# A change to a kernel

A Trainium2 kernel in raw Bass. Each change is traced through the code before it is run; then its result is given, and at the end why.

## The inputs

From the reference program:

~~~python
kernel_name = 'mk_rec_standalone_d1_rec_r8_0dc4d7'
~~~

The reference program's inputs, by name, type and shape:

~~~text
r_x_idx: int32 [2048, 26]
L0_rec_embed_table: float32 [26, 12500, 16]
L0_rec_w1_table: float32 [26, 12500]
L0_rec_w1_bias: float32 [1]
L0_rec_mlp_w1: float32 [416, 400]
L0_rec_mlp_b1: float32 [400]
L0_rec_mlp_w2: float32 [400, 400]
L0_rec_mlp_b2: float32 [400]
L0_rec_mlp_w3: float32 [400, 1]
L0_rec_mlp_b3: float32 [1]
L0_rec_cin_w0: float32 [128, 26, 26]
L0_rec_cin_w1: float32 [128, 128, 26]
L0_rec_cin_w2: float32 [128, 128, 26]
L0_rec_lin_w: float32 [384, 1]
L0_rec_lin_b: float32 [1]
~~~

## The kernel

This version passes the check below. Parts that the changes do not touch are left out, as marked.

~~~python
from contextlib import ExitStack
import numpy as np
import concourse.bass as bass
from concourse import mybir
F32 = mybir.dt.float32
F32R = mybir.dt.float32r
I32 = mybir.dt.int32
ALU = mybir.AluOpType
ACT = mybir.ActivationFunctionType
AX = mybir.AxisListType
P = 128
BANK = 512
QUAD = BANK // P
GROUPS = (9, 9, 8)
LOOKS = 4
FIRST_LOOK = 3
LEAD = 2
COLS = 98
WIDE = 26
SHARES = 4
def look_tables():
    rows = np.arange(P)[:, None] + P * np.arange(SHARES)[None, :]
    return rows.astype(np.float32), np.broadcast_to(np.arange(WIDE, dtype=np.float32), (P, WIDE))
def pair_tables(f_all, one, low, lin_row):
    first = [sum(GROUPS[:g]) for g in range(3)]
    within = [(first[g] + i, first[g] + j) for g in range(3) for i in range(GROUPS[g]) for j in range(i, GROUPS[g])]
    cross = [(first[g] + i, first[h] + j) for g, h in ((0, 1), (0, 2), (1, 2))
             for i in range(GROUPS[g]) for j in range(GROUPS[h])]
    nw = len(within)
    place = {p: n for n, p in enumerate(within)}
    columns = within + [None, cross[-1]] + cross[:-1] + [(x,) for x in range(f_all)]
    pick = np.zeros((P, 2, len(columns)), np.float32)
    for e in range(2):
        for c, pair in enumerate(columns):
            if pair is None:
                pick[one, e, c] = 1.0
            else:
                for x in pair:
                    pick[f_all * e + x, e, c] = 1.0
# ... lines 40 to 68 left out
def deepfm_cin_kernel(nc, x_idx, rows, w1_bias, mlp_w1, mlp_b1, mlp_w2, mlp_b2, mlp_w3, mlp_b3,
                      cin_w0, cin_w1, cin_w2, lin_w, lin_b, out):
    N, F = x_idx.shape
    R = rows.shape[1]
    D = R - 1
    V = rows.shape[0] // F
    K = cin_w0.shape[0]
    H = mlp_w1.shape[1]
    T = N // P
    HALF = F // 2
    N1, N2, N3 = GROUPS
    F2, F3 = N1, N1 + N2
    NW = sum(n * (n + 1) // 2 for n in GROUPS)
    ROW1 = NW
    NROW = NW + 1
    ORD = [N1 * N1, N2 * N2, N3 * N3]
    X12, X13, X23 = N1 * N2, N1 * N3, N2 * N3
    NX_ = X12 + X13 + X23
    WO = [0, ORD[0], ORD[0] + ORD[1]]
    XO = sum(ORD)
    LINO = XO + NX_
    NCOL = LINO + F
    NC = 3
    LIN = 96
    CK = [P, P, LIN + F]
    NQ = 4
    NU = NQ * NC
    NX = 2
    NPROD = NX + NU
    RING = 3
    C8 = D // 2
    XR = 2 * F
    ONE = XR
    LO = 64
    XK = LO + XR
    HR = H - 3 * P
    REST = LO + HR + 1
    HALF_P = P // 2
    LAST = V - COLS * (P - 1)
    YCOL = BANK - T
    assert COLS * P >= V > COLS * (P - 1) and WIDE * SHARES >= COLS and WIDE * R <= YCOL and K * F <= 2 * COLS * R
    assert K == P and XR < LO and NROW < P and NX_ - P - 1 == LIN and D == 16 and N % P == 0 and F == sum(GROUPS) and X12 <= P
    with ExitStack() as ctx:
        def sb(name, shape, dt=F32):
            return ctx.enter_context(nc.sbuf_tensor(name, shape, dt))
        def psum(name):
            return ctx.enter_context(nc.psum_tensor(name, [P, BANK], F32))
        def sem(name):
            return ctx.enter_context(nc.semaphore(name))
        BLOCKS = (("y12", 0, 0, WO[1], True, N2, N1, N2),
# ... lines 119 to 130 left out
        EMB = 4
        emb = [sb(f"emb{t}", [P, F, R]) for t in range(EMB)]
        by_pos = sb("by_pos", [P, D, F])
        xt = [sb(f"xt{b}", [P, C8, P], F32R) for b in range(2)]
        x32 = [sb(f"x32_{b}", [XK, 4, P]) for b in range(2)]
# ... lines 136 to 138 left out
        left = room_a[:, 0:2 * BANK].rearrange("p (q n) -> p q n", q=2)
# ... lines 140 to 159 left out
        LW = COLS * R
# ... lines 161 to 222 left out
        y_dram = [nc.dram_tensor(f"y{n}_scratch", (BLOCKS[n][5] * GROUPS[BLOCKS[n][1]] * BLOCKS[n][6] * BLOCKS[n][7],),
                                 F32).ap() for n in range(len(BLOCKS))]
        yl_dram = nc.dram_tensor("yl_scratch", (F, 2 * NX_), F32).ap()
        key_dram = nc.dram_tensor("key_scratch", (T * LOOKS, P), F32).ap()
        ps_s = [psum(f"ps_s{c}") for c in range(RING)]
# ... lines 228 to 234 left out
        m1_zeroed, const_ready, moved_zeroed = sem("m1_zeroed"), sem("const_ready"), sem("moved_zeroed")
        w2_in, w1_in, w0_in = [sem(f"w2_in{h}") for h in range(2)], sem("w1_in"), sem("w0_in")
        lin_in, m1_in, m2_in, small_in = sem("lin_in"), sem("m1_in"), sem("m2_in"), sem("small_in")
        m_done, m_copied, b_done, b_copied = sem("m_done"), sem("m_copied"), sem("b_done"), sem("b_copied")
# ... lines 239 to 248 left out
        m1_hi_ready, m2_hi_ready = sem("m1_hi_ready"), sem("m2_hi_ready")
        m1_lo_ready, m2_lo_ready, bias_ready = sem("m1_lo_ready"), sem("m2_lo_ready"), sem("bias_ready")
        look_zeroed, look_in, look_step = sem("look_zeroed"), [sem(f"look_in{i}") for i in range(LOOKS)], sem("look_step")
        look_hi_ready, look_lo_ready = sem("look_hi_ready"), sem("look_lo_ready")
        keys_out, keys_copied, keys_stored = sem("keys_out"), sem("keys_copied"), sem("keys_stored")
        keys_in = [sem(f"keys_in{b}") for b in range(2)]
        one_hot_ready, rows_out = sem("one_hot_ready"), sem("rows_out")
        look_masked, looked = sem("look_masked"), sem("looked")
        gathered = [sem(f"gathered{t}") for t in range(T)]
        by_pos_ready = sem("by_pos_ready")
        filled = sem("filled")
        hi_ready = sem("hi_ready")
        lo_ready = sem("lo_ready")
        quad_done, q_bank_free = sem("quad_done"), sem("q_bank_free")
        third_done, prod_ready, y_done = sem("third_done"), sem("prod_ready"), sem("y_done")
        tri_prod, tri_added, prod_added, folds = sem("tri_prod"), sem("tri_added"), sem("prod_added"), sem("folds")
        h1_zeroed = sem("h1_zeroed")
        h1_done, h1_ready, h1t_done = sem("h1_done"), sem("h1_ready"), sem("h1t_done")
        h1t_hi_ready, h1t_lo_ready = sem("h1t_hi_ready"), sem("h1t_lo_ready")
        h2_done, mlp_done, row_sums = sem("h2_done"), sem("mlp_done"), sem("row_sums")
        partial_ready, y_ready, out_stored = sem("partial_ready"), sem("y_ready"), sem("out_stored")
        def by_row_ps(n):
            return (ps_mlp, ps_y)[n // 4][:, n % 4 * P:(n % 4 + 1) * P]
        def x_no(t, h):
            return NPROD * t + h
        def s_no(t, u):
            return NPROD * t + NX + u
        def looks(t):
            return LOOKS if FIRST_LOOK <= t < T else 0
        def look_no(t, i):
            return LOOKS * (t - FIRST_LOOK) + i
        def looked_during(t):
            return LOOKS * max(0, min(t + LEAD, T - 1) - FIRST_LOOK + 1)
        LOOK_SPLIT = {3: 0, 5: 1, 7: 2, 9: 3}
        KEYS = {4: 0, 7: 1, 9: 2, 11: 3}
        ROWS = {3: 0, 6: 1, 8: 2, 11: 3}
        PICKED = {6: 0, 9: 1, 11: 2}
        CONSTS = 16
        MOVES = [3 + 2, 2 + 2, 1 + 2]
        block = ctx.enter_context(nc.Block())
        def leave(eng, n):
            name, g, c0, col, ab, n_b, n_c, n_d = BLOCKS[n]
            n_a, here = GROUPS[g], {"y12": y12, "y13": y13, "y23": y23}[name]
            run = n_c * n_d
            order = [[run, n_a], [n_a * run, n_b]] if ab else [[run, n_b * n_a]]
            eng.dma_start(bass.AP(y_dram[n].tensor, y_dram[n].offset, order + [[1, run]]),
                          here[:, c0:c0 + run]).then_inc(y_stored[n], 16)
        def move(eng, n):
            name, g, c0, col, ab, n_b, n_c, n_d = BLOCKS[n]
            n_a = GROUPS[g]
            eng.wait_ge(y_stored[n], 16)
            eng.dma_start(moved[0:n_a * n_c, g, col:col + n_b * n_d].rearrange("p (b d) -> p b d", d=n_d),
                          bass.AP(y_dram[n].tensor, y_dram[n].offset,
                                  [[n_d, n_a * n_c], [n_a * n_c * n_d, n_b], [1, n_d]])).then_inc(moved_in[g], 16)
        def move_lin(eng, g, col, n, row, offset, st_a):
            n_a = GROUPS[g]
            eng.dma_start(moved[0:n_a * n_a, g, LINO + col:LINO + col + n],
                          bass.AP(yl_dram.tensor, yl_dram.offset + row * 2 * NX_ + offset,
                                  [[st_a, n_a], [2 * NX_, n_a], [1, n]])).then_inc(moved_in[g], 16)
        @block.sync
        def _(sp):
            by_tile = x_idx.rearrange("(p t) f -> p t f", t=T)
            sp.dma_start(idx_raw[:, 0:1, :], by_tile[:, 0:1, :]).then_inc(idx0_in, 16)
            sp.dma_start(idx_raw[:, 1:T, :], by_tile[:, 1:T, :]).then_inc(idx_in, 16)
            for h in range(2):
                ls = slice(HALF_P * h, HALF_P * (h + 1))
                sp.dma_start(w2[0:HALF_P, ls], cin_w2[0:HALF_P, ls]).then_inc(w2_in[h], 16)
            sp.dma_start(w1[0:HALF_P], cin_w1[0:HALF_P]).then_inc(w1_in, 16)
            sp.dma_start(w0, cin_w0).then_inc(w0_in, 16)
            sp.dma_start(tables[:], tables_dram).then_inc(tables_in, 16)
            sp.dma_start(pick[:].rearrange("p e c -> p (e c)").bitcast(F32), pick_dram).then_inc(pick_in, 16)
            sp.wait_ge(m1_zeroed, 1)
            by_pair = mlp_w1.rearrange("(c k) h -> k c h", k=XR)
            sp.dma_start(m1_raw[0:XR, :, :], by_pair).then_inc(m1_in, 16)
            sp.dma_start(m1_raw[LO:XK, :, :], by_pair).then_inc(m1_in, 16)
            sp.dma_start(m1_raw[ONE:ONE + 1, C8 - 1, :], mlp_b1.rearrange("(o h) -> o h", o=1)).then_inc(m1_in, 16)
            for n, copies in enumerate((1, 1, 1, 2, 2, 3)):
# ... lines 326 to 337 left out
            W = 2 * NX_
# ... lines 339 to 361 left out
            for t in range(FIRST_LOOK, T):
                if t >= FIRST_LOOK + 2:
                    sp.wait_ge(one_hot_ready, look_no(t - 2, LOOKS))
                sp.dma_start(key_row[t % 2], key_dram[LOOKS * t:LOOKS * (t + 1), :].partition_broadcast(P)
                             ).then_inc(keys_in[t % 2], 16)
# ... lines 367 to 370 left out
        def _(pool):
            pool.iota(row_base[:], pattern=[[V, F]], base=0, channel_multiplier=0).then_inc(base_ready, 1)
            for t in range(T):
                if t < 2:
                    pool.wait_ge(ix_ready, t + 1)
                if t >= EMB:
                    pool.wait_ge(by_pos_ready, 2 * (t - EMB + 1))
                    pool.wait_ge(row_sums, t - EMB + 1)
                for f in range(F - looks(t)):
                    pool.indirect_dma_start(emb[t % EMB][:, f, :], None, rows,
                                            bass.IndirectOffsetOnAxis(row_ix[:, t, f:f + 1], 0)
                                            ).then_inc(gathered[t], 16)
        def within(mat, g, width):
            n, s = GROUPS[g], sum(GROUPS[:g])
            base = mat
            return bass.AP(base.tensor, base.offset + s * width + s, [list(base.ap)[0], [width, n], [1, n]])
        def across(mat, g, h, width, swapped=False):
            n, m = GROUPS[g], GROUPS[h]
            s, r = sum(GROUPS[:g]), sum(GROUPS[:h])
            off, st = (r * width + s, [[1, n], [width, m]]) if swapped else (s * width + r, [[width, n], [1, m]])
            return bass.AP(mat.tensor, mat.offset + off, [list(mat.ap)[0]] + st)
        ACROSS = ((0, 1, 0, X12), (0, 2, X12, X13), (1, 2, X12 + X13, X23))
        @block.scalar
        def _(act):
            for c in (2, 1, 0):
                act.dma_start(lin[:, c:c + 1], lin_w[c * K:(c + 1) * K, :]).then_inc(lin_in, 16)
            act.wait_ge(idx0_in, 16)
            for h in range(2):
                ls = slice(HALF_P * h, HALF_P * (h + 1))
                act.dma_start(w2[HALF_P:P, ls], cin_w2[HALF_P:P, ls]).then_inc(w2_in[h], 16)
            act.dma_start(w1[HALF_P:P], cin_w1[HALF_P:P]).then_inc(w1_in, 16)
            act.dma_start(w3_all[:], mlp_w3.rearrange("h o -> (o h)").partition_broadcast(P)).then_inc(small_in, 16)
            for c, v in enumerate((w1_bias, mlp_b3, lin_b)):
                act.dma_start(bias3[:, c:c + 1], v.partition_broadcast(P)).then_inc(small_in, 16)
            act.wait_ge(lin_in, 16 * 3)
            act.activation(m_lin2[:, F:F + 1], lin[:, 1:2], ACT.Copy).then_inc(m_copied, 1)
            act.wait_ge(m_done, 1)
            act.activation(m_lin2[:, 0:F], ps_y[:, 0:F], ACT.Copy).then_inc(m_copied, 1)
            act.wait_ge(w0_in, 16)
            for g in range(3):
                act.activation(ap_[:, WO[g]:WO[g] + ORD[g]].rearrange("p (i j) -> p i j", j=GROUPS[g]),
                               within(w0, g, F), ACT.Copy).then_inc(ap_ready, 1)
            def copy_by_position(t):
                act.wait_ge(gathered[t], 16 * (F - looks(t)))
                if looks(t):
                    act.wait_ge(looked, look_no(t, LOOKS))
                for h in range(2):
                    act.activation(by_pos[:, 8 * h:8 * h + 8, :],
                                   emb[t % EMB][:, :, 8 * h:8 * h + 8].rearrange("p f d -> p d f"),
                                   ACT.Copy).then_inc(by_pos_ready, 1)
            def x_high(t, h):
                act.wait_ge(filled, x_no(t, h) + 1)
                ps = ps_s[x_no(t, h) % RING][0:XR, :].rearrange("p (c n) -> p c n", c=4)
                act.activation(x32[t % 2][LO * h:LO * h + XR], ps, ACT.Copy)
                act.activation(xt[t % 2][0:XR, 4 * h:4 * h + 4, :], ps, ACT.Copy).then_inc(hi_ready, 1)
            def square(t, u):
                q, c = divmod(u, NC)
                ps, k = ps_s[s_no(t, u) % RING], (P, P, LIN)[c]
                act.wait_ge(filled, s_no(t, u) + 1)
                act.activation(z_hi[0:k, c, :], ps[0:k, :], ACT.Square)
                if c == 2:
                    act.activation(z_hi[LIN:LIN + F, c, :], ps[LIN:LIN + F, :], ACT.Copy)
                if c == 0:
                    if NQ * t + q >= 2:
                        act.wait_ge(prod_ready, NQ * t + q - 1)
                    act.activation(left[0:k, q % 2, :], ps[0:k, :], ACT.Square)
                act.activation(ps[0:k, :], ps[0:k, :], ACT.Square).then_inc(hi_ready, 1)
            def hidden1(t):
                act.wait_ge(h1_done, t + 1)
                if t == 0:
                    act.wait_ge(const_ready, CONSTS)
                act.activation(h1[:, 0:H], ps_mlp[:, 0:H], ACT.Relu)
                act.activation(h1[:, 3 * P + 32:3 * P + 96 - 32 + HR].rearrange("p (a b) -> p a b", b=HR)[:, 0:3:2, :],
                               ps_mlp[:, 3 * P:H].unsqueeze(1).to_broadcast([P, 2, HR]),
                               ACT.Relu).then_inc(h1_ready, 1)
            def hidden1_high(t):
                act.wait_ge(h1t_done, t + 1)
                act.activation(h1t_rest[:], ps_mlp[0:REST, 3 * P:BANK], ACT.Copy)
                act.activation(h1t_hi[:], ps_mlp[:, 0:3 * P].rearrange("p (c n) -> p c n", c=3),
                               ACT.Copy).then_inc(h1t_hi_ready, 1)
            def look_high(i):
                act.wait_ge(look_in[i], 48)
                act.activation(look_hi[i][:], look_raw[i][:], ACT.Copy).then_inc(look_hi_ready, 1)
            def second_high():
                act.wait_ge(m2_in, 16 * 6)
                act.activation(m2_hi[:], m2_raw[:, 0:3, :], ACT.Copy).then_inc(m2_hi_ready, 1)
                act.activation(m2_rest[:], m2_raw[0:REST, 3, :], ACT.Copy).then_inc(m2_hi_ready, 1)
            def tile(t):
                for u in range(NC, NU):
                    if u == NU - 1 and t + 1 < T:
                        copy_by_position(t + 1)
                    square(t, u)
                    if t == 0 and u in LOOK_SPLIT:
                        look_high(LOOK_SPLIT[u])
                    if t == 0 and u == 8:
                        second_high()
                    if u == 5:
                        hidden1(t)
                    if u == 7:
                        hidden1_high(t)
                    if u == 9:
                        act.activation(first_all[:], emb[t % EMB][:, :, D], ACT.Copy,
                                       accum_out=first[:, t:t + 1]).then_inc(row_sums, 1)
            def start_tile(t):
                x_high(t, 0)
                x_high(t, 1)
                for u in range(NC):
                    square(t, u)
            act.wait_ge(b_done, 1)
            for h in range(2):
                act.activation(b_a[:, HALF * h:HALF * (h + 1), :],
                               ps_q[h][:, 0:HALF * (F + 1)].rearrange("p (f g) -> p f g", g=F + 1),
                               ACT.Copy).then_inc(b_copied, 1)
            act.wait_ge(b_copied, 2)
            for g in range(3):
                act.activation(bp[:, WO[g]:WO[g] + ORD[g]].rearrange("p (i j) -> p i j", j=GROUPS[g]),
                               within(b_a, g, F + 1), ACT.Copy).then_inc(bp_ready, 1)
            act.activation(bp[:, LINO:NCOL], b_a[:, :, F], ACT.Copy).then_inc(bp_ready, 1)
            act.wait_ge(y_blocks, 1)
            act.activation(y12, ps_mlp[0:X12, 0:NX_], ACT.Copy).then_inc(y_copied, 1)
            act.wait_ge(y_blocks, 2)
            act.activation(y13, ps_y[0:X13, 0:X13 + X23], ACT.Copy).then_inc(y_copied, 1)
            act.activation(y23, ps_y[0:X23, X13 + X23:X13 + 2 * X23], ACT.Copy).then_inc(y_copied, 1)
            act.wait_ge(yl_block, 1)
            act.activation(yl, ps_s[2][0:F, 0:2 * NX_], ACT.Copy).then_inc(y_copied, 1)
            act.activation(t_own[:], ps_y[0:X12, BANK - N3:BANK], ACT.Copy).then_inc(t_copied, 1)
            act.wait_ge(keys_out, 1)
            act.activation(key_t[:], ps_s[0][0:T * LOOKS, 0:P], ACT.Copy).then_inc(keys_copied, 1)
            copy_by_position(0)
            act.wait_ge(moved_zeroed, 1)
            for n in range(3, 6):
                move(act, n)
            act.wait_ge(y_stored[6], 16)
            move_lin(act, 1, 0, N1, F2, NX_, N1)
            move_lin(act, 1, F3, N3, F2, X12 + X13, N3)
            move_lin(act, 2, 0, N1, F3, NX_ + X12, N1)
            move_lin(act, 2, F2, N2, F3, NX_ + X12 + X13, N2)
            x_high(0, 0)
            x_high(0, 1)
            act.wait_ge(m1_in, 16 * 3)
            act.activation(m1_hi[0:XK], m1_raw[0:XK], ACT.Copy).then_inc(m1_hi_ready, 1)
            act.wait_ge(by_row_done, 1)
            for n, k in enumerate(ORD + [F, P, NX_ - P]):
                w = NW if n == 3 else NROW
                act.activation(by_row[0:k, n, 0:w], by_row_ps(n)[0:k, 0:w], ACT.Copy).then_inc(by_row_copied, 1)
            for c, k in ((1, P), (2, LIN)):
                act.activation(zw_hi[0:k, c, 0:NROW], by_row_ps(c + 3)[0:k, 0:NROW], ACT.Copy,
                               scale=0.5).then_inc(zw_hi_ready, 1)
            act.wait_ge(t_step, 2)
            act.wait_ge(const_ready, CONSTS)
            for e in range(2):
                c = LO + F * e + F3
                act.activation(zt_hi[0:X12, e, c:c + N3], t_pad[:, LIN + F3:LIN + F], ACT.Copy,
                               scale=0.5).then_inc(zt_hi_ready, 1)
            act.wait_ge(zlin_done, 1)
            act.activation(zw_hi[LIN:LIN + F, 2, 0:NW], ps_q[0][LIN:LIN + F, 0:NW], ACT.Copy).then_inc(zw_hi_ready, 1)
            square(0, 0)
            square(0, 1)
            act.wait_ge(za_done, 1)
            act.activation(zw_hi[:, 0, 0:NROW], ps_t[:, 0:NROW], ACT.Copy).then_inc(zw_hi_ready, 1)
            square(0, 2)
            for t in range(T):
                tile(t)
# ... lines 534 to 536 left out
        def _(dve):
            dve.wait_ge(base_ready, 1)
            for n, ts in enumerate((slice(0, 1), slice(1, T))):
                dve.wait_ge(idx_in if n else idx0_in, 16)
                dve.tensor_scalar(idx_wrap[:, ts], idx_raw[:, ts], 0.0, float(V), ALU.is_lt,
                                  ALU.mult).then_inc(ix_step, 1)
# ... lines 543 to 546 left out
                dve.scalar_tensor_tensor(row_ix[:, ts], idx_wrap[:, ts], 0.0,
                                         row_base[:].unsqueeze(1).to_broadcast([P, ts.stop - ts.start, F]),
                                         ALU.max, ALU.add).then_inc(ix_ready, 1)
            dve.memset(m1_raw[32:LO], 0.0).then_inc(m1_zeroed, 1)
            dve.memset(ones[:], 1.0).then_inc(const_ready, 1)
            for b in range(2):
                dve.memset(xt[b][32:LO].bitcast(F32), 1.0).then_inc(const_ready, 1)
                dve.memset(xt[b][96:P].bitcast(F32), 0.0).then_inc(const_ready, 1)
                dve.memset(x32[b][32:LO], 0.0).then_inc(const_ready, 1)
            dve.memset(h1[:, 3 * P + HR:], 0.0).then_inc(h1_zeroed, 1)
            dve.wait_ge(h1_zeroed, 1)
# ... lines 558 to 567 left out
            MAGIC = 12582912.0
# ... lines 569 to 574 left out
            dve.wait_ge(look_step, 2)
            dve.tensor_scalar(look_step2[:], look_step1[:], MAGIC, None, ALU.add).then_inc(look_step, 1)
            dve.wait_ge(look_step, 3)
            dve.tensor_scalar(look_row[:], look_step2[:], -MAGIC, None, ALU.add).then_inc(look_step, 1)
            dve.wait_ge(look_step, 4)
            dve.scalar_tensor_tensor(look_col[:], look_row[:], -float(COLS), look_v[:], ALU.mult,
# ... lines 581 to 584 left out
            dve.wait_ge(look_step, 6)
            dve.tensor_scalar(look_step2[:], look_step1[:], MAGIC, None, ALU.add).then_inc(look_step, 1)
            dve.wait_ge(look_step, 7)
            dve.tensor_scalar(look_share[:], look_step2[:], -MAGIC, None, ALU.add).then_inc(look_step, 1)
            dve.wait_ge(look_step, 8)
            dve.scalar_tensor_tensor(look_key[:], look_share[:], float(P), look_row[:], ALU.mult,
# ... lines 591 to 600 left out
            dve.tensor_reduce(bias[:], bias3[:], AX.X, ALU.add).then_inc(bias_ready, 1)
            def x_low(t, h):
                dve.wait_ge(hi_ready, x_no(t, h) + 1)
                dve.tensor_tensor(xt[t % 2][LO:XK, 4 * h:4 * h + 4, :],
                                  ps_s[x_no(t, h) % RING][0:XR, :].rearrange("p (c n) -> p c n", c=4),
                                  xt[t % 2][0:XR, 4 * h:4 * h + 4, :].bitcast(F32),
                                  ALU.subtract).then_inc(lo_ready, 1)
            def z_low(t, u):
                k = CK[u % NC]
                dve.wait_ge(hi_ready, s_no(t, u) + 1)
                dve.tensor_tensor(z_lo[0:k, u % NC, :], ps_s[s_no(t, u) % RING][0:k, :],
                                  z_hi[0:k, u % NC, :].bitcast(F32), ALU.subtract).then_inc(lo_ready, 1)
            def times_left(t, q):
                dve.wait_ge(quad_done, NQ * t + q + 1)
                ps = ps_q[q % 2][0:NROW, :]
                dve.tensor_tensor(ps if q else acc[0][0:NROW, :], ps, left[0:NROW, q % 2, :],
                                  ALU.mult).then_inc(prod_ready, 1)
                if q == 0:
                    dve.nop().then_inc(q_bank_free, 1)
            def sum_of(q):
                return acc[q % 2] if q < NQ - 1 else prod_sum
            def add_product(t, q):
                dve.wait_ge(prod_ready, NQ * t + q + 1)
                if q == 3:
                    dve.wait_ge(tri_added, t + 1)
                    dve.wait_ge(q_bank_free, NQ * t + q)
                    if t:
                        dve.wait_ge(folds, t)
                dve.tensor_tensor(sum_of(q)[0:NROW, :], ps_q[q % 2][0:NROW, :], acc[(q - 1) % 2][0:NROW, :],
                                  ALU.add).then_inc(q_bank_free, 1)
            def times_third(t):
                dve.wait_ge(third_done, t + 1)
                dve.tensor_tensor(ps_t[0:XK, :], ps_t[0:XK, :], x32[t % 2][:].rearrange("p c n -> p (c n)"),
                                  ALU.mult).then_inc(tri_prod, 1)
            def add_third(t):
                s = acc[(NQ - 2) % 2][0:XK, :]
                dve.wait_ge(tri_prod, t + 1)
                dve.wait_ge(q_bank_free, NQ * t + NQ - 1)
                dve.tensor_tensor(s, ps_t[0:XK, :], s, ALU.add).then_inc(tri_added, 1)
            def fold(t):
                dve.wait_ge(q_bank_free, NQ * t + NQ)
                if t:
                    dve.wait_ge(y_done, t)
                dve.tensor_reduce(folded[0:NROW, :], prod_sum[0:NROW, :].rearrange("p (j n) -> p n j", j=QUAD), AX.X,
                                  ALU.add).then_inc(folds, 1)
            def hidden1_low(t):
                dve.wait_ge(h1t_hi_ready, t + 1)
                dve.tensor_tensor(h1t_rest[0:HR], ps_mlp[0:HR, 3 * P:BANK], h1t_rest[0:HR].bitcast(F32),
                                  ALU.subtract)
                dve.tensor_tensor(h1t_lo[:], ps_mlp[:, 0:3 * P].rearrange("p (c n) -> p c n", c=3),
                                  h1t_hi[:].bitcast(F32), ALU.subtract).then_inc(h1t_lo_ready, 1)
            def hidden2(t):
                dve.wait_ge(h2_done, t + 1)
                dve.scalar_tensor_tensor(h2w3, ps_mlp[:, 0:H], 0.0, w3_all[:], ALU.max, ALU.mult,
                                         accum_out=mlp_out[:, t:t + 1]).then_inc(mlp_done, 1)
            def tile(t):
                for u in range(NC, NU):
                    q = u // NC - 1
                    if u % NC == 2:
                        times_left(t, q)
                    z_low(t, u)
                    if u % NC == 2 and q:
                        add_product(t, q)
                    if u == 7:
                        hidden1_low(t)
                    if t == 0 and u - 2 in LOOK_SPLIT:
                        look_low(LOOK_SPLIT[u - 2])
                    if t == 0 and u == 10:
                        second_low()
                    if looks(t + LEAD):
                        if u in PICKED:
                            pick_row(t + LEAD, PICKED[u])
                        if u in KEYS:
                            keys_to_one_hot(t + LEAD, KEYS[u])
            def start_tile(t):
                x_low(t, 0)
                x_low(t, 1)
                times_left(t - 1, NQ - 1)
                times_third(t - 1)
                add_third(t - 1)
                if looks(t - 1 + LEAD):
                    pick_row(t - 1 + LEAD, LOOKS - 1)
                z_low(t, 0)
                add_product(t - 1, NQ - 1)
                z_low(t, 1)
                fold(t - 1)
                hidden2(t - 1)
                z_low(t, 2)
            def second_low():
                dve.wait_ge(m2_hi_ready, 2)
                dve.tensor_tensor(m2_lo[:], m2_raw[:, 0:3, :], m2_hi[:].bitcast(F32), ALU.subtract).then_inc(m2_lo_ready, 1)
                dve.tensor_tensor(m2_rest[32:32 + HR + 1], m2_raw[32:32 + HR + 1, 3, :],
                                  m2_rest[32:32 + HR + 1].bitcast(F32), ALU.subtract).then_inc(m2_lo_ready, 1)
            def look_low(i):
                dve.wait_ge(look_hi_ready, i + 1)
                dve.tensor_tensor(look_lo[i][:], look_raw[i][:], look_hi[i][:].bitcast(F32),
                                  ALU.subtract).then_inc(look_lo_ready, 1)
            def keys_to_one_hot(t, i):
                if i == 0:
                    dve.wait_ge(keys_in[t % 2], 16 * ((t - FIRST_LOOK) // 2 + 1))
                if look_no(t, i):
                    dve.wait_ge(rows_out, look_no(t, i))
                dve.tensor_tensor(one_hot[:], key_row[t % 2][:, i:i + 1, :].to_broadcast([P, SHARES, P]),
                                  share_row.unsqueeze(2).to_broadcast([P, SHARES, P]),
                                  ALU.is_equal).then_inc(one_hot_ready, 1)
            def pick_row(t, i):
                n = look_no(t, i)
                dve.wait_ge(rows_out, n + 1)
                if t >= EMB:
                    dve.wait_ge(by_pos_ready, 2 * (t - EMB + 1))
                    dve.wait_ge(row_sums, t - EMB + 1)
                by_place = ps_y[:, 0:WIDE * R].rearrange("p (c r) -> p c r", r=R)
                dve.scalar_tensor_tensor(by_place, place.unsqueeze(2).to_broadcast([P, WIDE, R]),
                                         look_place[:, t, i:i + 1], by_place, ALU.is_equal,
                                         ALU.mult).then_inc(look_masked, 1)
                dve.wait_ge(look_masked, n + 1)
                dve.tensor_reduce(emb[t % EMB][:, F - LOOKS + i, :], by_place.rearrange("p c r -> p r c"), AX.X,
                                  ALU.add).then_inc(looked, 1)
            dve.wait_ge(b_copied, 2)
            for g, h, c, n in ACROSS:
# ... lines 721 to 750 left out
            for e in range(2):
                c = LO + F * e + F3
                dve.wait_ge(zt_hi_ready, e + 1)
                dve.scalar_tensor_tensor(zt_lo[0:X12, e, c:c + N3], t_pad[:, LIN + F3:LIN + F], 0.5,
# ... lines 755 to 757 left out
            dve.tensor_tensor(zw_lo[LIN:LIN + F, 2, 0:NW], ps_q[0][LIN:LIN + F, 0:NW],
                              zw_hi[LIN:LIN + F, 2, 0:NW].bitcast(F32), ALU.subtract).then_inc(zw_lo_ready, 1)
            z_low(0, 0)
            z_low(0, 1)
            dve.wait_ge(zw_hi_ready, 4)
            dve.tensor_tensor(zw_lo[:, 0, 0:NROW], ps_t[:, 0:NROW], zw_hi[:, 0, 0:NROW].bitcast(F32),
                              ALU.subtract).then_inc(zw_lo_ready, 1)
            z_low(0, 2)
            for t in range(T):
                tile(t)
                if t + 1 < T:
                    start_tile(t + 1)
            hidden2(T - 1)
            dve.wait_ge(row_sums, T)
            dve.wait_ge(mlp_done, T)
            dve.wait_ge(bias_ready, 1)
            dve.scalar_tensor_tensor(partial[:], mlp_out[:], bias[:, 0:1], first[:], ALU.add,
                                     ALU.add).then_inc(partial_ready, 1)
            times_third(T - 1)
            add_third(T - 1)
            times_left(T - 1, NQ - 1)
            add_product(T - 1, NQ - 1)
            fold(T - 1)
            dve.wait_ge(partial_ready, 1)
            dve.wait_ge(y_done, T)
            dve.tensor_tensor(y[:], ps_y[:, YCOL:YCOL + T], partial[:], ALU.add).then_inc(y_ready, 1)
        @block.tensor
        def _(pe):
            pe.wait_ge(lin_in, 16 * 3)
            for h in range(2):
                ls = slice(HALF_P * h, HALF_P * (h + 1))
                pe.wait_ge(w2_in[h], 16 * 2)
                for g in range(F):
                    mm = pe.matmul(ps_y[ls, g:g + 1], w2[:, ls, g], lin[:, 2:3], start=True, stop=True)
# ... lines 792 to 799 left out
            pe.wait_ge(look_step, 10)
            pe.transpose(ps_s[0][0:T * LOOKS, 0:P], look_key[:].rearrange("p t i -> p (t i)"), ident).then_inc(keys_out, 1)
            pe.wait_ge(ap_ready, 6)
            pe.wait_ge(bp_ready, 7)
            X1, X2, X3, XE = XO, XO + X12, XO + X12 + X13, XO + NX_
            def swapped(mat, c, n, m):
                return mat[:, c:c + n * m].rearrange("p (a b) -> p b a", b=m)
# ... lines 807 to 813 left out
            pe.matmul(ps_y[0:X12, BANK - N3:BANK], ap_[:, X1:X2], bp[:, LINO + F3:NCOL],
                      start=True, stop=True).then_inc(y_blocks, 1)
            pe.matmul(ps_s[2][0:F, 0:NX_], bp[:, LINO:NCOL], ap_[:, X1:XE], start=True, stop=True)
            for c, n, m in ((X1, N1, N2), (X2, N1, N3), (X3, N2, N3)):
                o = NX_ + c - XO
                mm = pe.matmul(ps_s[2][0:F, o:o + n * m].rearrange("p (b a) -> p b a", a=n), bp[:, LINO:NCOL],
                               swapped(ap_, c, n, m), start=True, stop=True)
            mm.then_inc(yl_block, 1)
            for g, ps in enumerate((ps_q[0], ps_q[1], ps_t)):
                ws = slice(WO[g], WO[g] + ORD[g])
                pe.matmul(ps[0:ORD[g], 0:NCOL], ap_[:, ws], bp[:], start=True, stop=False)
                mm = pe.matmul(ps[0:ORD[g], XO:LINO], bp[:, ws], ap_[:, XO:LINO], start=False, stop=True)
            mm.then_inc(s_blocks, 1)
            pe.wait_ge(keys_copied, 1)
            pe.wait_ge(const_ready, CONSTS)
            def ring_bank(k):
                if k >= RING:
                    pe.wait_ge(lo_ready, k - RING + 1)
                return ps_s[k % RING]
            def x_half(t, h):
                ps = ring_bank(x_no(t, h))
                pe.wait_ge(by_pos_ready, 2 * t + h + 1)
                for c in range(4):
                    d = 2 * (4 * h + c)
                    mm = pe.transpose(ps[0:XR, c * P:(c + 1) * P],
                                      by_pos[:, d:d + 2, :].rearrange("p d f -> p (d f)"), ident)
                mm.then_inc(filled, 1)
            def picked(t, u):
                q, c = divmod(u, NC)
                h, e = divmod(q, 2)
                ps = ring_bank(s_no(t, u))
                if c == 0:
                    pe.wait_ge(lo_ready, x_no(t, h) + 1)
                pe.matmul(ps[0:CK[c], :], pick[:, e, c * P:c * P + CK[c]], xt[t % 2][:, 4 * h:4 * h + 4, :],
                          start=True, stop=True).then_inc(filled, 1)
            def main(t, u):
                q, c = divmod(u, NC)
                h, e = divmod(q, 2)
                g, k = NQ * t + q, CK[c]
                ps = ps_q[q % 2][0:NROW, :]
                if c == 0:
                    if g >= 2:
                        pe.wait_ge(q_bank_free, g - 1)
                pe.wait_ge(lo_ready, s_no(t, u) + 1)
                hi_x, lo_x = z_hi[0:k, c, :], z_lo[0:k, c, :]
                hi_w, lo_w = zw_hi[0:k, c, 0:NROW], zw_lo[0:k, c, 0:NROW]
                pe.matmul(ps, hi_w, lo_x, start=(c == 0), stop=False)
                pe.matmul(ps, lo_w, hi_x, start=False, stop=False)
                mm = pe.matmul(ps, hi_w, hi_x, start=False, stop=(c == NC - 1))
                if c == 1:
                    if q == 0 and t:
                        pe.wait_ge(tri_added, t)
                    w = slice(LO * (1 - h), LO * (1 - h) + XK)
                    pe.matmul(ps_t[0:XK, :], zt_hi[:, e, w], lo_x, start=(q == 0), stop=False)
                    pe.matmul(ps_t[0:XK, :], zt_lo[:, e, w], hi_x, start=False, stop=False)
                    mt = pe.matmul(ps_t[0:XK, :], zt_hi[:, e, w], hi_x, start=False, stop=(q == NQ - 1))
                    if q == NQ - 1:
                        mt.then_inc(third_done, 1)
                if c == NC - 1:
                    mm.then_inc(quad_done, 1)
            def sum_products(t):
                if looked_during(t):
                    pe.wait_ge(looked, looked_during(t))
                pe.wait_ge(folds, t + 1)
                pe.matmul(ps_y[:, YCOL + t:YCOL + t + 1], folded[0:NROW, :], ones[0:NROW, :],
                          start=True, stop=True).then_inc(y_done, 1)
            def hidden1(t):
                if t == 0:
                    pe.wait_ge(m1_hi_ready, 1)
                    pe.wait_ge(m1_lo_ready, 1)
                if t:
                    pe.wait_ge(mlp_done, t)
                x = xt[t % 2]
                pe.wait_ge(lo_ready, x_no(t, 1) + 1)
                for c in range(C8):
                    pe.matmul(ps_mlp[:, 0:H], x[0:XK, c, :], m1_hi[0:XK, c, :], start=(c == 0), stop=False)
                for c in range(C8):
                    mm = pe.matmul(ps_mlp[:, 0:H], x[0:96, c, :], m1_lo[0:96, c, :], start=False, stop=(c == C8 - 1))
                mm.then_inc(h1_done, 1)
            def hidden1_transposed(t):
                pe.wait_ge(h1_ready, t + 1)
                for c, k in ((0, P), (1, P), (2, P), (3, REST)):
                    mm = pe.transpose(ps_mlp[0:k, c * P:(c + 1) * P], h1[:, c * P:c * P + k], ident)
                mm.then_inc(h1t_done, 1)
            def hidden2(t):
                if t == 0:
                    pe.wait_ge(m2_hi_ready, 2)
                    pe.wait_ge(m2_lo_ready, 2)
                pe.wait_ge(h1t_lo_ready, t + 1)
                for c in range(3):
                    pe.matmul(ps_mlp[:, 0:H], h1t_lo[:, c, :], m2_hi[:, c, :], start=(c == 0), stop=False)
                    pe.matmul(ps_mlp[:, 0:H], h1t_hi[:, c, :], m2_lo[:, c, :], start=False, stop=False)
                    pe.matmul(ps_mlp[:, 0:H], h1t_hi[:, c, :], m2_hi[:, c, :], start=False, stop=False)
                mm = pe.matmul(ps_mlp[:, 0:H], h1t_rest[:], m2_rest[:], start=False, stop=True)
                mm.then_inc(h2_done, 1)
            def look_rows(t, i):
                n = look_no(t, i)
                if n < LOOKS:
                    pe.wait_ge(look_lo_ready, i + 1)
                if n:
                    pe.wait_ge(looked, n)
                pe.wait_ge(one_hot_ready, n + 1)
                for j in range(SHARES):
                    ws = slice(j * WIDE * R, min((j + 1) * WIDE, COLS) * R)
                    o = ps_y[:, 0:ws.stop - ws.start]
                    pe.matmul(o, one_hot[:, j, :], look_hi[i][:, ws], start=(j == 0), stop=False)
                    mm = pe.matmul(o, one_hot[:, j, :], look_lo[i][:, ws], start=False, stop=(j == SHARES - 1))
                mm.then_inc(rows_out, 1)
# ... lines 922 to 938 left out
            pe.wait_ge(pick_in, 16)
            for u in range(NC):
                picked(0, u)
            pe.wait_ge(by_row_copied, 6)
# ... lines 943 to 951 left out
                      stop=True).then_inc(za_done, 1)
            pe.wait_ge(zw_lo_ready, 4)
            pe.wait_ge(zt_lo_ready, 2)
            for t in range(T):
                after = t + 1 if t + 1 < T else None
                for u in range(NU):
                    main(t, u)
                    if u + NC < NU:
                        picked(t, u + NC)
                    if u == 1 and t:
                        sum_products(t - 1)
                    if u == 2:
                        hidden1(t)
                    if u == 4:
                        hidden1_transposed(t)
                    if u == 8 and after is None:
                        hidden2(t)
                    if looks(t + LEAD):
                        if u in ROWS:
                            look_rows(t + LEAD, ROWS[u])
                    if after is not None:
                        if u == 9:
                            x_half(after, 0)
                        if u == 10:
                            x_half(after, 1)
                if after is None:
                    sum_products(t)
                else:
                    picked(after, 0)
                    hidden2(t)
                    picked(after, 1)
                    picked(after, 2)
def kernel(**inputs):
    import numpy as np
    import concourse.bacc as bacc
    from concourse.bass_utils import run_bass_kernel_spmd
    nc = bacc.Bacc("TRN2", target_bir_lowering=False, num_devices=1)
    emb = np.ascontiguousarray(inputs["L0_rec_embed_table"])
    first = np.ascontiguousarray(inputs["L0_rec_w1_table"])
    fields, vocab, dim = emb.shape
    arrays = {"x_idx": np.ascontiguousarray(inputs["r_x_idx"]),
              "rows": np.concatenate([emb.reshape(fields * vocab, dim), first.reshape(fields * vocab, 1)], axis=1)}
    for name in ("w1_bias", "mlp_w1", "mlp_b1", "mlp_w2", "mlp_b2", "mlp_w3", "mlp_b3",
                 "cin_w0", "cin_w1", "cin_w2", "lin_w", "lin_b"):
        arrays[name] = np.ascontiguousarray(inputs["L0_rec_" + name])
    w1 = arrays["mlp_w1"]
    arrays["mlp_w1"] = np.ascontiguousarray(w1.reshape(fields, dim, -1).transpose(1, 0, 2)).reshape(w1.shape)
    args = [nc.dram_tensor(k, a.shape, mybir.dt.from_np(a.dtype), kind="ExternalInput").ap() for k, a in arrays.items()]
    out = nc.dram_tensor("out", (arrays["x_idx"].shape[0], 1), F32, kind="ExternalOutput").ap()
    deepfm_cin_kernel(nc, *args, out)
    return run_bass_kernel_spmd(nc, [arrays], core_ids=[0]).results[0]["out"]
~~~

## The check

Each version is built for the chip and then run in the instruction-level simulator with its race detector on. The run must end, and the outputs must be finite and agree with the reference within bounds. A version can fail by a data race, a semaphore race, a deadlock, NaN or inf, wrong values, a read of memory that it has not written, or a refusal by the build. The simulator fills memory that was never written with NaN and refuses most reads of bytes that still belong to an earlier tile.

## Change 1, to the kernel above

~~~diff
--- before.py
+++ after.py
@@ -15,6 +15,7 @@
 LOOKS = 4
 FIRST_LOOK = 3
 LEAD = 2
+EARLY = 18
 COLS = 98
 WIDE = 26
 SHARES = 4
@@ -255,10 +256,12 @@
         one_hot_ready, rows_out = sem("one_hot_ready"), sem("rows_out")
         look_masked, looked = sem("look_masked"), sem("looked")
         gathered = [sem(f"gathered{t}") for t in range(T)]
+        gathered_late = sem("gathered_late")
         by_pos_ready = sem("by_pos_ready")
         filled = sem("filled")
         hi_ready = sem("hi_ready")
         lo_ready = sem("lo_ready")
+        x32_ready, left_ready = sem("x32_ready"), sem("left_ready")
         quad_done, q_bank_free = sem("quad_done"), sem("q_bank_free")
         third_done, prod_ready, y_done = sem("third_done"), sem("prod_ready"), sem("y_done")
         tri_prod, tri_added, prod_added, folds = sem("tri_prod"), sem("tri_added"), sem("prod_added"), sem("folds")
@@ -313,6 +316,7 @@
             for h in range(2):
                 ls = slice(HALF_P * h, HALF_P * (h + 1))
                 sp.dma_start(w2[0:HALF_P, ls], cin_w2[0:HALF_P, ls]).then_inc(w2_in[h], 16)
+            sp.wait_ge(w2_in[0], 16 * 2)
             sp.dma_start(w1[0:HALF_P], cin_w1[0:HALF_P]).then_inc(w1_in, 16)
             sp.dma_start(w0, cin_w0).then_inc(w0_in, 16)
             sp.dma_start(tables[:], tables_dram).then_inc(tables_in, 16)
@@ -379,7 +383,7 @@
                 for f in range(F - looks(t)):
                     pool.indirect_dma_start(emb[t % EMB][:, f, :], None, rows,
                                             bass.IndirectOffsetOnAxis(row_ix[:, t, f:f + 1], 0)
-                                            ).then_inc(gathered[t], 16)
+                                            ).then_inc(gathered[t] if t < T - 1 or f < EARLY else gathered_late, 16)
         def within(mat, g, width):
             n, s = GROUPS[g], sum(GROUPS[:g])
             base = mat
@@ -398,6 +402,7 @@
             for h in range(2):
                 ls = slice(HALF_P * h, HALF_P * (h + 1))
                 act.dma_start(w2[HALF_P:P, ls], cin_w2[HALF_P:P, ls]).then_inc(w2_in[h], 16)
+            act.wait_ge(w2_in[0], 16 * 2)
             act.dma_start(w1[HALF_P:P], cin_w1[HALF_P:P]).then_inc(w1_in, 16)
             act.dma_start(w3_all[:], mlp_w3.rearrange("h o -> (o h)").partition_broadcast(P)).then_inc(small_in, 16)
             for c, v in enumerate((w1_bias, mlp_b3, lin_b)):
@@ -410,6 +415,16 @@
             for g in range(3):
                 act.activation(ap_[:, WO[g]:WO[g] + ORD[g]].rearrange("p (i j) -> p i j", j=GROUPS[g]),
                                within(w0, g, F), ACT.Copy).then_inc(ap_ready, 1)
+            def copy_last_early():
+                act.wait_ge(gathered[T - 1], 16 * EARLY)
+                act.wait_ge(looked, look_no(T - 1, LOOKS))
+                for fs in (slice(0, EARLY), slice(F - LOOKS, F)):
+                    act.activation(by_pos[:, :, fs], emb[(T - 1) % EMB][:, fs, 0:D].rearrange("p f d -> p d f"), ACT.Copy)
+            def copy_last_late():
+                fs = slice(EARLY, F - LOOKS)
+                act.wait_ge(gathered_late, 16 * (F - LOOKS - EARLY))
+                act.activation(by_pos[:, :, fs], emb[(T - 1) % EMB][:, fs, 0:D].rearrange("p f d -> p d f"),
+                               ACT.Copy).then_inc(by_pos_ready, 2)
             def copy_by_position(t):
                 act.wait_ge(gathered[t], 16 * (F - looks(t)))
                 if looks(t):
@@ -421,8 +436,8 @@
             def x_high(t, h):
                 act.wait_ge(filled, x_no(t, h) + 1)
                 ps = ps_s[x_no(t, h) % RING][0:XR, :].rearrange("p (c n) -> p c n", c=4)
-                act.activation(x32[t % 2][LO * h:LO * h + XR], ps, ACT.Copy)
                 act.activation(xt[t % 2][0:XR, 4 * h:4 * h + 4, :], ps, ACT.Copy).then_inc(hi_ready, 1)
+                act.activation(x32[t % 2][LO * h:LO * h + XR], ps, ACT.Copy).then_inc(x32_ready, 1)
             def square(t, u):
                 q, c = divmod(u, NC)
                 ps, k = ps_s[s_no(t, u) % RING], (P, P, LIN)[c]
@@ -430,11 +445,12 @@
                 act.activation(z_hi[0:k, c, :], ps[0:k, :], ACT.Square)
                 if c == 2:
                     act.activation(z_hi[LIN:LIN + F, c, :], ps[LIN:LIN + F, :], ACT.Copy)
+                act.activation(ps[0:k, :], ps[0:k, :], ACT.Square).then_inc(hi_ready, 1)
                 if c == 0:
+                    act.wait_ge(hi_ready, s_no(t, u) + 1)
                     if NQ * t + q >= 2:
                         act.wait_ge(prod_ready, NQ * t + q - 1)
-                    act.activation(left[0:k, q % 2, :], ps[0:k, :], ACT.Square)
-                act.activation(ps[0:k, :], ps[0:k, :], ACT.Square).then_inc(hi_ready, 1)
+                    act.activation(left[0:k, q % 2, :], ps[0:k, :], ACT.Copy).then_inc(left_ready, 1)
             def hidden1(t):
                 act.wait_ge(h1_done, t + 1)
                 if t == 0:
@@ -457,9 +473,12 @@
                 act.activation(m2_rest[:], m2_raw[0:REST, 3, :], ACT.Copy).then_inc(m2_hi_ready, 1)
             def tile(t):
                 for u in range(NC, NU):
-                    if u == NU - 1 and t + 1 < T:
+                    if u == NU - 1 and t + 1 < T - 1:
                         copy_by_position(t + 1)
                     square(t, u)
+                    if u == NU - 1 and t + 1 == T - 1:
+                        copy_last_early()
+                        copy_last_late()
                     if t == 0 and u in LOOK_SPLIT:
                         look_high(LOOK_SPLIT[u])
                     if t == 0 and u == 8:
@@ -672,6 +691,18 @@
                             pick_row(t + LEAD, PICKED[u])
                         if u in KEYS:
                             keys_to_one_hot(t + LEAD, KEYS[u])
+            def start_last():
+                t = T - 1
+                times_left(t - 1, NQ - 1)
+                times_third(t - 1)
+                add_third(t - 1)
+                add_product(t - 1, NQ - 1)
+                fold(t - 1)
+                hidden2(t - 1)
+                x_low(t, 0)
+                x_low(t, 1)
+                for u in range(NC):
+                    z_low(t, u)
             def start_tile(t):
                 x_low(t, 0)
                 x_low(t, 1)
@@ -765,8 +796,10 @@
             z_low(0, 2)
             for t in range(T):
                 tile(t)
-                if t + 1 < T:
+                if t + 1 < T - 1:
                     start_tile(t + 1)
+                elif t + 1 < T:
+                    start_last()
             hidden2(T - 1)
             dve.wait_ge(row_sums, T)
             dve.wait_ge(mlp_done, T)
@@ -832,6 +865,8 @@
                 return ps_s[k % RING]
             def x_half(t, h):
                 ps = ring_bank(x_no(t, h))
+                if h == 0 and t:
+                    pe.wait_ge(left_ready, NQ * t)
                 pe.wait_ge(by_pos_ready, 2 * t + h + 1)
                 for c in range(4):
                     d = 2 * (4 * h + c)
@@ -842,6 +877,10 @@
                 q, c = divmod(u, NC)
                 h, e = divmod(q, 2)
                 ps = ring_bank(s_no(t, u))
+                if c == 0 and q:
+                    pe.wait_ge(left_ready, NQ * t + q)
+                if u in (1, 2):
+                    pe.wait_ge(x32_ready, 2 * t + u)
                 if c == 0:
                     pe.wait_ge(lo_ready, x_no(t, h) + 1)
                 pe.matmul(ps[0:CK[c], :], pick[:, e, c * P:c * P + CK[c]], xt[t % 2][:, 4 * h:4 * h + 4, :],
@@ -958,7 +997,7 @@
                     main(t, u)
                     if u + NC < NU:
                         picked(t, u + NC)
-                    if u == 1 and t:
+                    if u == 1 and 0 < t < T - 1:
                         sum_products(t - 1)
                     if u == 2:
                         hidden1(t)
@@ -969,7 +1008,7 @@
                     if looks(t + LEAD):
                         if u in ROWS:
                             look_rows(t + LEAD, ROWS[u])
-                    if after is not None:
+                    if after is not None and after < T - 1:
                         if u == 9:
                             x_half(after, 0)
                         if u == 10:
@@ -977,8 +1016,14 @@
                 if after is None:
                     sum_products(t)
                 else:
+                    if after == T - 1:
+                        hidden2(t)
+                        sum_products(t)
+                        x_half(after, 0)
+                        x_half(after, 1)
                     picked(after, 0)
-                    hidden2(t)
+                    if after < T - 1:
+                        hidden2(t)
                     picked(after, 1)
                     picked(after, 2)
 def kernel(**inputs):
~~~

### Trace

1. Hunks in order.
- `EARLY = 18`: a split point over fields.
- New semaphores `gathered_late`, `x32_ready`, `left_ready`.
- SP and ACT wait for `w2_in[0]` at 32 before loading w1.
- Pool: in tile T-1, fields from 18 on increment `gathered_late`.
- `copy_last_early` and `copy_last_late` write `by_pos` from `emb[(T-1) % 4]`; the late copy adds 2 to `by_pos_ready`.
- `x_high`: `xt` with `hi_ready` comes first, then `x32` with `x32_ready`.
- `square`: the in-place square increments `hi_ready`; then for c == 0 `left` is a Copy of the squared bank.
- ACT `tile`: the last copy moves behind `square(T-2, 11)`.
- DVE: `start_last` replaces `start_tile(T-1)`.
- PE: waits on `left_ready` and `x32_ready`; for the last tile `x_half`, `hidden2` and `sum_products` move.

2. Can the `w2_in[0]` wait block? SP issues its half first, and ACT issues its half after `idx0_in`, which SP has already fed. The two DMAs add 16 + 16 = 32, the full total, and both waits follow the issues. Nothing but those DMAs feeds it. It closes.

3. Gather counts. `F = sum(GROUPS)` = 26 and `looks(T-1)` = 4, so Pool issues f = 0..21. Fields 0..17 give 16*18 = 288 on `gathered[T-1]`, and `act.wait_ge(gathered[T - 1], 16 * EARLY)` asks for all of it. Fields 18..21 give 64 = 16*(26-4-18). Each wait is for a full total, so partial DMA completions cannot satisfy it. Tiles before T-1 keep `gathered[t]`.

4. Do the copies cover `by_pos`? They cover 0:18, 22:26 and 18:22, over all 16 positions and 128 partitions. Fields 22..25 come from `pick_row`, guarded by `looked` at 4(T-4)+4 = 4(T-3), the total. The last `pick_row(T-1, 3)` runs in DVE `start_tile(T-2)`, which still exists. In `start_last`, `looks(T-2+LEAD)` is `looks(T)` = 0, so dropping that call loses nothing.

5. `by_pos_ready` before the late copy is 2(T-1); afterwards it is 2T. `x_half(T-1, h)` waits for 2(T-1)+h+1, met by the jump of 2. The early copies carry no increment, but they precede the late one on ACT, whose queue is strict FIFO. The older `x32` write likewise depended on a later increment of its queue. Is 2 legal on a compute instruction? The Trainium skill's overview says compute semaphores step by 1, while its DMA page speaks of multiples for DMA only; no printed line of the kernel uses 2 on a compute instruction. This stays a modest build risk, not a proven refusal.

6. Overwrite of `by_pos`: `x_half(T-2)` read it, and ACT passed `filled` for both halves in `start_tile(T-2)`. It closes. `row_sums` at u == 9 of tile T-1 reads all fields behind the late wait on the same queue.

7. `x_high` releases DVE before `x32` is read out. Can PE overwrite the bank early? Bank index 14t returns at k = 14t+3, which is `s_no(t,1)`; `picked(t,1)` waits for `x32_ready` 2t+1. Bank 14t+1 returns at `picked(t,2)`, which waits for 2t+2. Both match.

8. Does `times_third` see `x32`? It waits `third_done`, from `main(t,10)`, which lies behind `picked(t,1)` and `picked(t,2)` on PE. The WAR on `x32[t%2]` is closed because `x_half(t)` needs `lo_ready` from `z_low(t-1,9)`, later on DVE than `times_third(t-2)`.

9. `left` now reads the squared bank: `act.wait_ge(hi_ready, s_no(t, u) + 1)` awaits ACT's own increment, so the read is not stale. Copy of the square equals the former Square. PE reuse: bank of u = 0 returns at `picked(t,3)`, q = 1, wait 4t+1; u = 3 at `picked(t,6)`, wait 4t+2; u = 6 at `picked(t,9)`, wait 4t+3; u = 9, index 14t+11, returns at 14(t+1), `x_half(t+1,0)`, wait 4(t+1). All four are guarded.

10. Is `left` complete when `times_left(t,q)` reads it? `quad_done` needs `main(t,3q+2)`, whose `z_low` follows a `hi_ready` that ACT issues after that `left`. It closes. The overwrite guard `prod_ready >= 4t+q-1` is unchanged.

11. Cycle through `left_ready`? `picked(t,6)` at PE u = 3 needs `square(t,3)`'s left, which needs `prod_ready` 4t, from `times_left(t-1,3)`, needing only `quad_done` 4t. `picked(t,9)` needs `prod_ready` 4t+1, from `quad_done` 4t+1 after `main(t,2)`. `x_half(t+1,0)` at u = 9 needs `prod_ready` 4t+2, after `main(t,5)`. No cycle. `square(0,0)` and `square(0,3)` skip the wait.

12. Concurrent accesses to one bank: ACT's `x32` or `left` copy can overlap DVE's `x_low` or `z_low` on the same `ps_s` bank. Both only read, so no data changes; the writes to that bank are guarded by steps 7 and 9. The Trainium skill's PSUM page, however, counts read against read by two engines as a collision on silicon. Whether the check's detector does so is not shown. This is the largest risk.

13. Last transition. PE after `main(T-2,11)`: `hidden2(T-2)`, then `sum_products(T-2)` waiting `folds` T-1, then both `x_half`. DVE `start_last` does `times_left`, `times_third`, `add_third`, `add_product`, `fold`, all fed by finished PE work. `fold(T-2)` waits `y_done` T-2, given by `sum_products(T-3)` at tile T-2, u == 1, still admitted by `0 < t < T - 1`. DVE `hidden2(T-2)` waits `h2_done` T-1, issued first by PE. Only then does DVE wait on `hi_ready` for x. No cycle.

14. Counts of `y_done`: the T-1 tile drops its call at u == 1, and the moved call replaces it once; the total remains T. `fold(T-1)` waits T-1, reached. `looked_during(T-2)` is 4(T-3), reached per step 4. `hidden1(T-1)` waits `mlp_done` T-1, given in `start_last`.

15. `x_half(T-1,0)` waits `lo_ready` for `z_low(T-2,9)` and half 1 for `z_low(T-2,10)`, both from tile T-2. `picked(T-1,0)` needs `x_low(T-1,0)`, which DVE reaches. The ring order x0, x1, u0 is kept, and `lo_ready` order in `start_last` is the same. ACT's `start_tile` call lies in lines left out; the printed body fits it.

16. Weighing: no ordering, count or coverage fault follows from the printed lines. The riskiest new access is the late read of a `ps_s` bank by `left` and `x32`, closed against PE by `pe.wait_ge(left_ready, ...)` and `pe.wait_ge(x32_ready, 2 * t + u)`. Read-read bank sharing with DVE and the increment of 2 remain doubts. The forecast is that the version passes.

Verdict before the run: it passes the check (chance of passing: 72 in 100).

### Result

The version failed with a data race.

~~~text
PsumBankConflict: PSUM bank conflict (core 0): DVE READ(ps_s0) and the earlier Activation READ(ps_s0) both use PSUM bank 0, partitions 0-31, and nothing orders them: the earlier instruction is Activation instruction #38 and engine DVE is only synchronized with Activation instructions through #37.
Prior Instruction I-1323 : ACT Activation out=[dt.float32@x32_0_set:[[512, 52], [1, 512]]] in=[dt.float32@ps_s0_set:[[512, 52], [1, 512]], 0, 1, 0] func=ActivationFunctionType.Copy  update:S[x32_ready]++1
Current Instruction I-2530 : DVE TensorTensor wait:S[hi_ready]>=1 out=[dt.float32r@xt0_set+65536:[[1024, 52], [1, 512]]] in=[dt.float32@ps_s0_set:[[512, 52], [1, 512]], dt.float32@xt0_set:[[1024, 52], [1, 512]]] op=AluOpType.subtract  update:S[lo_ready]++1
~~~

## Trying a fix

Step 12 found it: ACT instruction #38 (I-1323) is the `x32` copy, while DVE I-2530 in `x_low` waits only `hi_ready` >= 1, covering #37. `x_low` needs `x32_ready`; `z_low` at c == 0 needs `left_ready` for the same slip. Waiting there keeps the change's split increments.

~~~diff
--- before.py
+++ after.py
@@ -621,4 +621,5 @@
             def x_low(t, h):
                 dve.wait_ge(hi_ready, x_no(t, h) + 1)
+                dve.wait_ge(x32_ready, 2 * t + h + 1)
                 dve.tensor_tensor(xt[t % 2][LO:XK, 4 * h:4 * h + 4, :],
                                   ps_s[x_no(t, h) % RING][0:XR, :].rearrange("p (c n) -> p c n", c=4),
@@ -628,4 +629,6 @@
                 k = CK[u % NC]
                 dve.wait_ge(hi_ready, s_no(t, u) + 1)
+                if u % NC == 0:
+                    dve.wait_ge(left_ready, NQ * t + u // NC + 1)
                 dve.tensor_tensor(z_lo[0:k, u % NC, :], ps_s[s_no(t, u) % RING][0:k, :],
                                   z_hi[0:k, u % NC, :].bitcast(F32), ALU.subtract).then_inc(lo_ready, 1)
~~~

Both DVE reads now follow the last ACT read of their bank. The new counts close: `left` for quad g needs `prod_ready` g-1, and DVE runs that `times_left` before the matching `z_low`, in `start_tile` and `start_last` too. `x32` needs nothing more than its own `x_high`. What remains is a second fault in the reordered last tile, which the first message could have hidden; that risk looks small. Chance of passing: 86 in 100.

The patched version passed the check.

The pass confirms that the two added waits remove the reported race and that their counts close without a deadlock; the patched version was not run on a chip. The patch cures the fault. It gives up the early release: `x_low`, and `z_low` at c == 0, again wait for ACT's last read of the bank. PE's waits on `x32_ready` and `left_ready` remain, though `lo_ready` now implies them. The message names only the `x32` pair, which the `x_low` wait orders; the `z_low` wait rests on reading the code and was not tested alone.

## Why change 1 failed

The deciding rule is in the Trainium skill's PSUM page: two engines must not access one bank and quadrant at once, reads against reads included. In the passing kernel `hi_ready` stood on ACT's last access to the bank, behind the reads that fill `x32` and `left`. That page measures `PSUM_COLLISION` and mostly wrong read data for overlapping ScalarE and VectorE reads, so both are to be expected on a chip whenever these overlap. The failing version was not run on one.

The trace in hindsight. Step 12 reached the exact pair, ACT's `x32` or `left` copy beside DVE's `x_low` or `z_low`, and then let it go with "Both only read, so no data changes". It cited the Trainium skill's rule that reads collide, called the detector's view unknown, and step 16 still forecast a pass. Step 16's "no ordering, count or coverage fault follows from the printed lines" is false, since this pair has no order. The check's failure list does not name a PSUM bank conflict, but it names data races, and the result reports this conflict as one. The printed `.then_inc(hi_ready, 1)` followed by another read of `ps`, with DVE waiting only for `hi_ready`, was enough to show it.

"No data changes" is also false for the chip, where colliding reads mostly return wrong data. Steps 7 and 9 checked the moved reads against PE's overwrite but not against DVE's reads, and step 16 offered those waits as what closes them. Step 10 closed `left` for `times_left`, not for `z_low` on the bank.

The doubt in step 5 about `.then_inc(by_pos_ready, 2)` was no build refusal: that line stays in the patched version, which passed.

To carry over. When a PSUM read is moved behind the increment that releases another engine to the same bank and quadrant, check it against that engine's reads as well as against later writes. Reads of one bank and quadrant by two engines need an order too.
